# A change to a kernel

A Trainium2 kernel in Tile for eight cores. Each change is traced through the code before it is run; then its result is given, and at the end why.

## The inputs

From the reference program:

~~~python
kernel_name = 'mk_vit_tower_d1_tok_img256_r4_be659f'
~~~

The reference program's inputs, by name, type and shape, before any split over the cores:

~~~text
x: bfloat16 [16, 64, 128, 64]
L0_tok_W: bfloat16 [64, 1152]
L0_attn_Wk: bfloat16 [64, 64]
L0_attn_Wq: bfloat16 [64, 64]
L0_attn_Wv: bfloat16 [64, 64]
L0_attn_Wlr: bfloat16 [64, 1]
L0_attn_blr: bfloat16 [1]
L0_attn_Ws: bfloat16 [2, 64, 64]
L0_attn_bs: bfloat16 [2, 64]
L0_ffn_gate_w: bfloat16 [64, 16]
L0_ffn_gate_b: bfloat16 [16]
L0_ffn_w1: bfloat16 [16, 64, 128]
L0_ffn_w2: bfloat16 [16, 64, 128]
L0_ffn_w3: bfloat16 [16, 128, 64]
~~~

## The kernel

This version passes the check below.

~~~python
import math
import ml_dtypes
import numpy as np
from concourse import mybir
BF = mybir.dt.bfloat16
F16 = mybir.dt.float16
F32 = mybir.dt.float32
ACT = mybir.ActivationFunctionType
OP = mybir.AluOpType
ENG = mybir.EngineType
LR = 0.001
WD = 0.01
EPS_ADAM = 1e-8
LN_EPS = 1e-5
GSCALE = (2.0 / 64.0) * 0.1 * 0.5
NE = 16
NU = 2 * NE
NSEL = 4
def input_shard_spec():
    return {"x": (("core_a", "core_b", "hbm"), None, None, None)}
C_ID, C_CEN, C_J, C_DFT, C_TIE, C_END = 0, 128, 256, 384, 400, 416
def _consts():
    c = np.zeros((128, C_END), np.float32)
    c[:, C_ID : C_ID + 128] = np.eye(128)
    blk = np.kron(np.eye(2), np.ones((64, 64))) / 64.0
    c[:, C_CEN : C_CEN + 128] = np.eye(128) - blk
    c[:, C_J : C_J + 128] = blk
    for g in range(2):
        for f in range(9):
            for p in range(16):
                ang = 2.0 * math.pi * f * p / 16.0
                c[64 * g + f, C_DFT + p] = math.cos(ang) / 4.0
                c[64 * g + 9 + f, C_DFT + p] = -math.sin(ang) / 4.0
    c[:, C_TIE : C_TIE + 16] = -np.arange(16) * 2.0**-20
    return c.astype(np.float16)
def _sel():
    c = np.zeros((32, NSEL, 128), np.float32)
    for e in range(NSEL):
        for b in range(2):
            c[16 * b + e, e, 64 * b : 64 * b + 64] = 1.0
    return c.reshape(32, -1).astype(np.float16)
def kernel(tc, ins, outs):
    nc = tc.nc
    out = outs[0]
    x = ins["x"]
    W = ins["L0_tok_W"]
    Ws = ins["L0_attn_Ws"]
    consts_d = nc.inline_tensor(_consts(), name="consts_tab")
    sel_d = nc.inline_tensor(_sel(), name="sel_tab")
    V, S, P, T = nc.vector, nc.scalar, nc.gpsimd, nc.tensor
    H = [slice(0, 512), slice(512, 1024)]
    HALF = [slice(0, 64), slice(64, 128)]
    with (
        tc.sbuf_pool(name="const", bufs=1) as cp,
        tc.sbuf_pool(name="work", bufs=1) as wp,
        tc.sbuf_pool(name="rot", bufs=2) as rp,
        tc.manual_schedule(engines={ENG.PE, ENG.Activation, ENG.DVE, ENG.Pool}),
    ):
        def ct(shape, name, dt=BF):
            return cp.tile(shape, dt, name=name)
        wt = ct([128, 32, 64], "wt")
        cst = ct([128, C_END], "cst", F16)
        S.dma_start(out=cst[:], in_=consts_d[:, :])
        for g in range(2):
            nc.sync.dma_start(
                out=wt[64 * g : 64 * g + 18, :, :],
                in_=W[32 * g : 32 * g + 32, :].rearrange("d (r c) -> r d c", c=64),
            )
        xt = ct([128, 136, 64], "xt")
        xv = x.rearrange("b c t v -> (b c) t v")
        cuts = [0, 40, 72, 104, 128]
        for a, b in zip(cuts[:-1], cuts[1:]):
            nc.sync.dma_start(out=xt[:, a:b, :], in_=xv[:, a:b, :])
        wc = ct([128, 5, 64], "wc")
        wlr = ct([128, 1], "wlr")
        bsc = ct([128, 2], "bsc")
        blr = ct([128, 1], "blr")
        gw = ct([128, 16], "gw")
        gb = ct([128, 16], "gb")
        for b in range(2):
            S.dma_start(out=wc[HALF[b], 0, :], in_=ins["L0_attn_Wk"][:, :])
        S.preload_act_table_set("natural_log_exp_and_others")
        bdw = ct([128, 5, 128], "bdw")
        junk = ct([128, 512], "junk")
        V.memset(junk[:].bitcast(mybir.dt.uint32), 0)
        P.memset(bdw[:], 0.0)
        for b in range(2):
            P.dma_start(out=wc[HALF[b], 3:5, :], in_=Ws.rearrange("l d e -> d l e"))
        for b in range(2):
            P.dma_start(out=wlr[HALF[b], :], in_=ins["L0_attn_Wlr"][:, :])
        for b in range(2):
            P.dma_start(out=wc[HALF[b], 2, :], in_=ins["L0_attn_Wv"][:, :])
        for b in range(2):
            P.dma_start(out=wc[HALF[b], 1, :], in_=ins["L0_attn_Wq"][:, :])
        for b in range(2):
            P.dma_start(out=bsc[HALF[b], :], in_=ins["L0_attn_bs"].rearrange("l d -> d l"))
        P.dma_start(
            out=blr[:], in_=ins["L0_attn_blr"].rearrange("(a o) -> a o", a=1).to_broadcast([128, 1])
        )
        for b in range(2):
            P.dma_start(out=gw[HALF[b], :], in_=ins["L0_ffn_gate_w"][:, :])
        P.dma_start(
            out=gb[:],
            in_=ins["L0_ffn_gate_b"].rearrange("(a e) -> a e", a=1).to_broadcast([128, 16]),
        )
        w1t = ct([128, NE, 128], "w1t")
        w2t = ct([128, NE, 128], "w2t")
        w3t = ct([128, NE, 64], "w3t")
        selt = ct([32, NSEL, 128], "selt", F16)
        def late_loads():
            P.dma_start(out=selt[:], in_=sel_d[:, :].rearrange("q (e m) -> q e m", m=128))
            for t, n in ((w1t, "L0_ffn_w1"), (w2t, "L0_ffn_w2")):
                for b in range(2):
                    P.dma_start(out=t[HALF[b], :, :], in_=ins[n].rearrange("e d h -> d e h"))
            P.dma_start(out=w3t[:], in_=ins["L0_ffn_w3"].rearrange("e h o -> h e o"))
        ident = cst[:, C_ID : C_ID + 128]
        cen = cst[:, C_CEN : C_CEN + 128]
        jmat = cst[:, C_J : C_J + 128]
        epsc = ct([128, 1], "epsc", F32)
        V.memset(epsc[:], LN_EPS)
        identb = ct([128, 128], "identb")
        V.tensor_copy(out=identb[:], in_=ident)
        nj = ct([128, 128], "nj")
        V.tensor_scalar_mul(out=nj[:], in0=jmat, scalar1=-1.0)
        i2 = ct([64, 128], "i2")
        V.tensor_copy(out=i2[:, 0:64], in_=ident[0:64, 0:64])
        V.tensor_copy(out=i2[:, 64:128], in_=ident[0:64, 0:64])
        weff = ct([128, 16, 64], "weff", F16)
        WkW1 = ct([128, 128], "WkW1")
        W2T = ct([128, 128], "W2T")
        WkT = ct([128, 128], "WkT")
        h16 = wp.tile([128, 1024], F16, name="h16")
        xn = wp.tile([128, 1024], F16, name="xn")
        q16 = wp.tile([128, 1024], F16, name="q16")
        qlo = wp.tile([128, 1024], F16, name="qlo")
        xq = wp.tile([128, 1024], F16, name="xq")
        s1q = wp.tile([128, 1024], F16, name="s1q")
        s2q = wp.tile([128, 1024], F16, name="s2q")
        hhi = wp.tile([128, 1024], F16, name="hhi")
        hlo = wp.tile([128, 1024], F16, name="hlo")
        xn2 = wp.tile([128, 1024], BF, name="xn2")
        with tc.psum_pool(name="pacc", bufs=1) as pacc:
            acc = [pacc.tile([128, 512], F32, name=f"acc{n}") for n in range(2)]
            with tc.psum_pool(name="pw", bufs=1) as pw:
                wps = pw.tile([128, 2, 512], F32, name="wps", tag="wps")
                warm = pw.tile([128, 512], F32, name="warm")
                for _ in range(9):
                    T.matmul(warm[:], lhsT=junk[:, 0:128], rhs=junk[:], start=True, stop=True)
                for g in range(2):
                    for d in range(32):
                        for b in range(2):
                            T.matmul(
                                wps[HALF[b], g, 16 * d : 16 * d + 16],
                                lhsT=wt[64 * g : 64 * g + 18, d, :],
                                rhs=cst[64 * g : 64 * g + 18, C_DFT : C_DFT + 16],
                                start=True,
                                stop=True,
                                tile_position=(64 * g, 64 * b),
                            )
                for _ in range(3):
                    T.matmul(warm[:], lhsT=junk[:, 0:128], rhs=junk[:], start=True, stop=True)
                for g in range(2):
                    ps = slice(8 * g, 8 * g + 8)
                    src = wps[:].rearrange("q g (d p) -> q g d p", p=16)[:, :, :, ps]
                    dst = weff[:, ps, :].rearrange("q p (g d) -> q g d p", g=2)
                    if g == 0:
                        V.tensor_copy(out=dst, in_=src)
                    else:
                        S.activation(out=dst, in_=src, func=ACT.Copy)
                def stage1(*qs, ps=range(16)):
                    for p in ps:
                        for b in range(2):
                            for q in qs:
                                n, k = divmod(q, 2)
                                o = 1 - b if n == 1 else b
                                t0 = 32 * q + p
                                T.matmul(
                                    acc[n][HALF[o], 256 * k : 256 * k + 256],
                                    lhsT=weff[HALF[b], p, :],
                                    rhs=xt[HALF[b], t0 : t0 + 25 : 8, :],
                                    start=(p == 0 and k == 0),
                                    stop=(p == 15),
                                    tile_position=(64 * b, 64 * o),
                                    skip_group_check=True,
                                )
                stage1(0)
                for b in range(2):
                    P.tensor_copy(out=bdw[HALF[b], :, HALF[b]], in_=wc[HALF[b], :, :])
                Wk, Wq, Wv, W1, W2 = (bdw[:, i, :] for i in range(5))
                wkv = ct([128, 128], "wkv", F16)
                P.tensor_sub(out=wkv[:], in0=Wk, in1=Wv)
                wlr_rep = ct([128, 128], "wlr_rep")
                P.memset(wlr_rep[:], 0.0)
                for b in range(2):
                    P.tensor_copy(
                        out=wlr_rep[HALF[b], HALF[b]], in_=wlr[HALF[b], :].to_broadcast([64, 64])
                    )
                bcol = ct([128, 2], "bcol", F32)
                P.tensor_copy(out=bcol[:], in_=bsc[:])
                hbcol = ct([128, 2], "hbcol", F32)
                P.tensor_scalar_mul(out=hbcol[:], in0=bsc[:], scalar1=0.5)
                hblr = ct([128, 1], "hblr", F32)
                P.tensor_scalar_mul(out=hblr[:], in0=blr[:], scalar1=0.5)
                late_loads()
                nbd = ct([128, 2, 128], "nbd", F16)
                P.memset(nbd[:], 0.0)
                k_tm = wp.tile([128, 8, 2, 65], BF, name="k_tm")
                x1_tm = wp.tile([128, 8, 2, 65], BF, name="x1_tm")
                P.memset(k_tm[:, :, :, 64:65], 1.0)
                P.memset(x1_tm[:, :, :, 64:65], 1.0)
                wdec = ct([128, 2, 65], "wdec", F32)
                P.tensor_scalar_mul(out=wdec[:, :, 0:64], in0=wc[:, 3:5, :], scalar1=1.0 - LR * WD)
                P.tensor_scalar_mul(out=wdec[:, :, 64], in0=bsc[:], scalar1=1.0 - LR * WD)
                bdg = ct([128, 32], "bdg")
                P.memset(bdg[:], 0.0)
                for b in range(2):
                    P.tensor_copy(out=bdg[HALF[b], 16 * b : 16 * b + 16], in_=gw[HALF[b], :])
                gbias = ct([128, 16], "gbias", F32)
                P.tensor_add(out=gbias[:], in0=gb[:], in1=cst[:, C_TIE : C_TIE + 16])
                def spin(t, k):
                    for _ in range(k):
                        T.matmul(t[:], lhsT=junk[:, 0:128], rhs=junk[:], start=True, stop=True)
                def center(n):
                    T.matmul(
                        acc[n][:], lhsT=nj[:], rhs=h16[:, H[n]], start=False, stop=True,
                        skip_group_check=True,
                    )
                    t = rp.tile([128, 512], F16, name="sq")
                    S.activation(out=t[:], in_=acc[n][:], func=ACT.Square)
                    return t
                def rstd(pv):
                    lv = rp.tile([128, 512], F32, name="lv")
                    S.activation(out=lv[:], in_=pv[:], func=ACT.Ln, bias=epsc[:])
                    rs = rp.tile([128, 512], F32, name="rs")
                    S.activation(out=rs[:], in_=lv[:], func=ACT.Exp, scale=-0.5)
                    return rs
                stage1(1, 2)
                V.tensor_copy(
                    out=xt[:, 128:136, :], in_=xt[:, 127:128, :].to_broadcast([128, 8, 64])
                )
                S.activation(out=h16[:, H[0]], in_=acc[0][:], func=ACT.Copy)
                stage1(3, ps=range(8))
                sq0 = center(0)
                stage1(3, ps=range(8, 13))
                pv0 = pw.tile([128, 512], F32, name="pv0")
                T.matmul(pv0[:], lhsT=jmat, rhs=sq0[:], start=True, stop=True)
                rs = rstd(pv0)
                stage1(3, ps=range(13, 16))
                V.tensor_copy(out=h16[:, H[1]], in_=acc[1][:])
                V.tensor_mul(out=xn[:, H[0]], in0=acc[0][:], in1=rs[:])
                tp = pw.tile([128, 2, 128], BF, name="tp", tag="warm")
                T.transpose(tp[:, 0, :], Wk, identb)
                T.transpose(tp[:, 1, :], W2, identb)
                kk = pw.tile([128, 128], F32, name="kk")
                V.tensor_copy(out=WkT[:], in_=tp[:, 0, :])
                V.tensor_copy(out=W2T[:], in_=tp[:, 1, :])
                T.matmul(kk[:], lhsT=WkT[:], rhs=W1, start=True, stop=True)
                V.tensor_copy(out=WkW1[:], in_=kk[:])
                warm2 = pw.tile([128, 512], F32, name="warm2", tag="wps")
                sq1 = center(1)
                spin(warm2, 2)
                pv1 = pw.tile([128, 512], F32, name="pv1", tag="pv0")
                T.matmul(pv1[:], lhsT=jmat, rhs=sq1[:], start=True, stop=True)
                spin(warm2, 4)
                rs = rstd(pv1)
                S.preload_act_table_set("silu_and_others")
                V.tensor_mul(out=xn[:, H[1]], in0=acc[1][:], in1=rs[:])
            with tc.psum_pool(name="pp", bufs=6) as pp:
                def mm(name, dt=F32):
                    if dt == BF:
                        return pp.tile([128, 8, 128], BF, name=name, tag="mm")
                    return pp.tile([128, 512], F32, name=name, tag="mm")
                x1 = wp.tile([128, 1024], BF, name="x1")
                gg = wp.tile([128, 1024], BF, name="gg")
                da1 = wp.tile([128, 1024], BF, name="da1")
                da2 = wp.tile([128, 1024], BF, name="da2")
                da1_tm = wp.tile([128, 8, 128], BF, name="da1_tm")
                da2_tm = wp.tile([128, 8, 128], BF, name="da2_tm")
                def two(name):
                    return [rp.tile([128, 512], BF, name=name) for _ in range(2)]
                s1, s2, th, d1, d2 = map(two, ("s1", "s2", "th", "d1", "d2"))
                def f_a1(n):
                    t = mm("a1")
                    T.matmul(t[:], lhsT=WkW1[:], rhs=xn[:, H[n]], start=True, stop=True)
                    return t
                def fwd1(n):
                    a1 = f_a1(n)
                    pk = mm("pk")
                    T.matmul(pk[:], lhsT=Wk, rhs=xn[:, H[n]], start=True, stop=True)
                    S.activation(out=s1[n][:], in_=a1[:], func=ACT.Silu, bias=bcol[:, 0:1])
                    V.tensor_add(out=x1[:, H[n]], in0=pk[:], in1=s1[n][:])
                def alr(n):
                    pl = mm("pl")
                    T.matmul(pl[:], lhsT=wlr_rep[:], rhs=xn[:, H[n]], start=True, stop=True)
                    S.activation(out=th[n][:], in_=pl[:], func=ACT.Tanh, bias=hblr[:], scale=0.5)
                def fwd2(n):
                    a2 = mm("a2")
                    T.matmul(a2[:], lhsT=W2, rhs=x1[:, H[n]], start=True, stop=True)
                    S.activation(out=s2[n][:], in_=a2[:], func=ACT.Silu, bias=bcol[:, 1:2])
                    return a2
                def dsilu(out_, a_, l):
                    S.activation(
                        out=out_[:], in_=a_[:], func=ACT.Derivative_silu, bias=bcol[:, l : l + 1]
                    )
                def ktm(n):
                    kt = mm("kt")
                    for j in range(4):
                        T.matmul(
                            kt[:, 128 * j : 128 * j + 128],
                            lhsT=xn[:, 512 * n + 128 * j : 512 * n + 128 * j + 128],
                            rhs=Wk, start=True, stop=True,
                        )
                    o, i = (
                        k_tm[:, 4 * n : 4 * n + 4, :, 0:64],
                        kt[:].rearrange("q (j b d) -> q j b d", j=4, b=2),
                    )
                    if n == 0:
                        V.tensor_copy(out=o, in_=i)
                    else:
                        S.activation(out=o, in_=i, func=ACT.Copy)
                def pe_tr(src, n, name):
                    t = mm(name, BF)
                    for j in range(4):
                        T.transpose(
                            t[:, j, :], src[:, 512 * n + 128 * j : 512 * n + 128 * j + 128], identb
                        )
                    return t
                pes = []
                def err_a(n):
                    pe = mm("pe")
                    pes.append(pe)
                    T.matmul(pe[:], lhsT=wkv[:], rhs=xn[:, H[n]], start=True, stop=False)
                    T.matmul(pe[:], lhsT=identb, rhs=s1[n][:], start=False, stop=False)
                def err_b(n):
                    T.matmul(pes[n][:], lhsT=identb, rhs=s2[n][:], start=False, stop=True)
                    V.scalar_tensor_tensor(
                        out=gg[:, H[n]], in0=th[n][:], scalar=1.0, in1=pes[n][:],
                        op0=OP.add, op1=OP.mult,
                    )
                def x1tm(n):
                    t = pe_tr(x1, n, "xtr")
                    V.tensor_copy(
                        out=x1_tm[:, 4 * n : 4 * n + 4, :, 0:64],
                        in_=t[:, 0:4, :].rearrange("q j (b d) -> q j b d", b=2),
                    )
                def back1(n):
                    pd = mm("pd")
                    T.matmul(pd[:], lhsT=identb, rhs=gg[:, H[n]], start=True, stop=False)
                    T.matmul(pd[:], lhsT=W2T[:], rhs=da2[:, H[n]], start=False, stop=True)
                    V.tensor_mul(out=da1[:, H[n]], in0=pd[:], in1=d1[n][:])
                mine = wp.tile([64, 2, 65], BF, name="mine")
                def grad(l, xx, dd):
                    pg = mm("pg")
                    for i in range(16):
                        j, b = divmod(i, 2)
                        T.matmul(
                            pg[0:64, 0:65], lhsT=dd[:, j, HALF[b]], rhs=xx[:, j, b, :],
                            start=(i == 0), stop=(i == 15),
                        )
                    V.tensor_copy(out=mine[:, l, :], in_=pg[0:64, 0:65])
                fwd1(0)
                fwd1(1)
                alr(0)
                err_a(0)
                alr(1)
                a2_0 = fwd2(0)
                a2_1 = fwd2(1)
                S.preload_act_table_set("derivative_silu_and_others")
                err_a(1)
                err_b(0)
                err_b(1)
                dsilu(d2[0], a2_0, 1)
                dsilu(d2[1], a2_1, 1)
                x1tm(0)
                x1tm(1)
                ktm(0)
                a1 = f_a1(0)
                dsilu(d1[0], a1, 0)
                V.tensor_mul(out=da2[:, H[0]], in0=gg[:, H[0]], in1=d2[0][:])
                a1 = f_a1(1)
                dsilu(d1[1], a1, 0)
                ktm(1)
                V.tensor_mul(out=da2[:, H[1]], in0=gg[:, H[1]], in1=d2[1][:])
                back1(0)
                back1(1)
                tt = [pe_tr(da2, 0, "tda"), pe_tr(da2, 1, "tda")]
                for n in range(2):
                    S.activation(
                        out=da2_tm[:, 4 * n : 4 * n + 4, :], in_=tt[n][:, 0:4, :], func=ACT.Copy
                    )
                tt = [pe_tr(da1, 0, "tda"), pe_tr(da1, 1, "tda")]
                for n in range(2):
                    V.tensor_copy(out=da1_tm[:, 4 * n : 4 * n + 4, :], in_=tt[n][:, 0:4, :])
                grad(1, x1_tm, da2_tm)
                grad(0, k_tm, da1_tm)
                S.preload_act_table_set("silu_and_others")
                every = wp.tile([64, 8, 130], BF, name="every")
                with tc.collective(
                    replica_groups=[list(range(8))], shared_outs=[every[:]], sems=1
                ) as cc:
                    (recv,) = cc.sems
                    inc = cc.remote_dma_broadcast_einops(
                        every[:], mine[:].rearrange("p l c -> p (l c)"), remote_sem=recv,
                        repeat="R p f -> S p R f",
                    )
                    cc.wait_inc(recv, inc, acquire=[every[:]])
                pqs = []
                for n in range(2):
                    pq = mm("pq")
                    pqs.append(pq)
                    T.matmul(pq[:], lhsT=Wq, rhs=xn[:, H[n]], start=True, stop=True)
                    S.activation(out=q16[:, H[n]], in_=pq[:], func=ACT.Copy)
                    V.tensor_sub(out=qlo[:, H[n]], in0=pq[:], in1=q16[:, H[n]])
                def spinm(k):
                    t = mm("warm")
                    spin(t, k)
                spinm(2)
                nb = wp.tile([128, 2], F32, name="nb")
                for l in range(2):
                    pgs = mm("pgs")
                    for r in range(8):
                        for b in range(2):
                            T.matmul(
                                pgs[HALF[b], 0:64],
                                lhsT=every[:, r, 65 * l : 65 * l + 64],
                                rhs=identb[0:64, 0:64],
                                start=(r == 0), stop=(r == 7),
                            )
                    for r in range(8):
                        T.matmul(
                            pgs[:, 64:65], lhsT=i2[:], rhs=every[:, r, 65 * l + 64 : 65 * l + 65],
                            start=(r == 0), stop=(r == 7),
                        )
                    gab = rp.tile([128, 65], F32, name="gab")
                    S.activation(out=gab[:], in_=pgs[:, 0:65], func=ACT.Abs)
                    V.tensor_scalar_add(out=gab[:], in0=gab[:], scalar1=EPS_ADAM / GSCALE)
                    V.reciprocal(out=gab[:], in_=gab[:])
                    gs = rp.tile([128, 65], F32, name="gs")
                    V.tensor_mul(out=gs[:], in0=pgs[:, 0:65], in1=gab[:])
                    for b in range(2):
                        s_ = HALF[b]
                        V.scalar_tensor_tensor(
                            out=nbd[s_, l, s_], in0=gs[s_, 0:64], scalar=-LR,
                            in1=wdec[s_, l, 0:64], op0=OP.mult, op1=OP.add,
                        )
                    V.scalar_tensor_tensor(
                        out=nb[:, l : l + 1], in0=gs[:, 64:65], scalar=-LR,
                        in1=wdec[:, l, 64:65], op0=OP.mult, op1=OP.add,
                    )
                def r1(n):
                    a1 = mm("qa1")
                    T.matmul(a1[:], lhsT=nbd[:, 0, :], rhs=q16[:, H[n]], start=True, stop=True)
                    S.activation(out=s1q[:, H[n]], in_=a1[:], func=ACT.Silu, bias=nb[:, 0:1])
                    V.tensor_add(out=xq[:, H[n]], in0=q16[:, H[n]], in1=s1q[:, H[n]])
                def r2(n):
                    a2 = mm("qa2")
                    T.matmul(a2[:], lhsT=nbd[:, 1, :], rhs=xq[:, H[n]], start=True, stop=True)
                    S.activation(out=s2q[:, H[n]], in_=a2[:], func=ACT.Silu, bias=nb[:, 1:2])
                for t in (q16, qlo):
                    for n in range(2):
                        T.matmul(
                            acc[n][:], lhsT=cen, rhs=t[:, H[n]], start=False, stop=True,
                            skip_group_check=True,
                        )
                r1(0)
                r1(1)
                spinm(2)
                r2(0)
                r2(1)
                for t in (s1q, s2q):
                    for n in range(2):
                        T.matmul(
                            acc[n][:], lhsT=cen, rhs=t[:, H[n]], start=False, stop=True,
                            skip_group_check=True,
                        )
                S.preload_act_table_set("natural_log_exp_and_others")
                sqs = []
                for n in range(2):
                    sq2 = rp.tile([128, 512], F16, name="sq")
                    sqs.append(sq2)
                    S.activation(out=sq2[:], in_=acc[n][:], func=ACT.Square)
                for n in range(2):
                    V.tensor_copy(out=hhi[:, H[n]], in_=acc[n][:])
                    V.tensor_sub(out=hlo[:, H[n]], in0=acc[n][:], in1=hhi[:, H[n]])
            with tc.psum_pool(name="pm", bufs=3) as pm:
                def pair(name):
                    return pm.tile([128, 2, 512], F32, name=name, tag="pair")
                got = cp.tile([128, 2, 8, 512], BF, name="got")
                dispb = [cp.tile([128, NE, 512], BF, name=f"dispb{n}") for n in range(2)]
                sls, xss, hids = {}, {}, {}
                def m_sel(e):
                    db = pacc.tile([128, 512], F32, name="db", tag="acc1")
                    T.matmul(db[:], lhsT=selt[:, e, :], rhs=dT[:, H[0]], start=True, stop=True)
                    xs = rp.tile([128, 512], BF, name="xs", bufs=6)
                    V.tensor_mul(out=xs[:], in0=xn2[:, H[0]], in1=db[:])
                    xss[e] = xs
                def m_h1(u):
                    c, e = divmod(u, NE)
                    t = pair("h1")
                    for b in range(2):
                        T.matmul(
                            t[:, b, :], lhsT=w1t[HALF[b], e, :], rhs=xn2[HALF[b], H[c]],
                            start=True, stop=True,
                        )
                    sl = rp.tile([128, 2, 512], BF, name="sl", bufs=6)
                    S.activation(out=sl[:], in_=t[:], func=ACT.Silu)
                    sls[u] = sl
                def m_xs(u):
                    c, e = divmod(u, NE)
                    xs = rp.tile([128, 512], BF, name="xs", bufs=6)
                    P.tensor_mul(out=xs[:], in0=xn2[:, H[c]], in1=dispb[c][:, e, :])
                    xss[u] = xs
                def m_h2(u):
                    c, e = divmod(u, NE)
                    t = pair("h2")
                    for b in range(2):
                        T.matmul(
                            t[:, b, :], lhsT=w2t[HALF[b], e, :], rhs=xss[u][HALF[b], :],
                            start=True, stop=True,
                        )
                    hid = rp.tile([128, 2, 512], BF, name="hid", bufs=6)
                    V.tensor_mul(out=hid[:], in0=t[:], in1=sls[u][:])
                    hids[u] = hid
                def m_w3(u):
                    c, e = divmod(u, NE)
                    for b in range(2):
                        T.matmul(
                            y[c][HALF[b], :], lhsT=w3t[:, e, :], rhs=hids[u][:, b, :],
                            start=False, stop=(e == NE - 1), skip_group_check=True,
                        )
                def m_res(c):
                    for i, t in enumerate((h16, q16, s1q, s2q)):
                        T.matmul(
                            y[c][:], lhsT=ident, rhs=t[:, H[c]], start=(i == 0), stop=False,
                            skip_group_check=True,
                        )
                def finish(c):
                    yb = rp.tile([128, 512], BF, name="yb")
                    S.activation(
                        out=yb[:].rearrange("q (j jj v) -> q jj j v", j=4, jj=2),
                        in_=y[c][:].rearrange("q (jj j v) -> q jj j v", jj=2, j=4), func=ACT.Copy,
                    )
                    pz = pacc.tile([128, 4, 128], BF, name=f"pz{c}", tag=f"acc{c}")
                    for j in range(4):
                        T.transpose(pz[:, j, :], yb[:, 128 * j : 128 * j + 128], identb)
                    yt = wp.tile([128, 2, 4, 64], BF, name=f"yt{c}")
                    pzv = pz[:].rearrange("q j (b d) -> q b j d", b=2)
                    if c == 0:
                        V.tensor_copy(out=yt[:], in_=pzv)
                    else:
                        for b in range(2):
                            V.tensor_copy(out=yt[:, b], in_=pzv[:, 1 - b])
                    with tc.collective(
                        replica_groups=[list(range(8))], shared_outs=[got[:, c, :, :]], sems=1
                    ) as cc:
                        (recv,) = cc.sems
                        inc = cc.remote_dma_broadcast_einops(
                            got[:, c, :, :], yt[:].rearrange("q b j d -> q (b j d)"),
                            remote_sem=recv, repeat="R p f -> S p R f",
                        )
                        cc.wait_inc(recv, inc, acquire=[got[:, c, :, :]])
                    ov = out.rearrange("rb (v h jj j) d -> h jj v rb (j d)", v=64, h=2, jj=2)
                    for jj in range(2):
                        nc.sync.dma_start(
                            out=ov[c, jj],
                            in_=got[HALF[jj], c, :, :].rearrange("v r (b f) -> v (r b) f", b=2),
                        )
                pv = pair("pv")
                lg = pair("lg")
                wrm = pair("wrm")
                def junkmm(t, k):
                    for _ in range(k):
                        T.matmul(t, lhsT=junk[:, 0:128], rhs=junk[:], start=True, stop=True)
                for n in range(2):
                    for j in range(4):
                        k = 4 * n + j
                        T.matmul(
                            lg[:, 1, 2 * k : 2 * k + 2],
                            lhsT=sqs[n][:, 128 * j : 128 * j + 128],
                            rhs=cst[:, C_J : C_J + 128 : 64], start=True, stop=True,
                        )
                    T.matmul(pv[:, n, :], lhsT=jmat, rhs=sqs[n][:], start=True, stop=True)
                for n in range(2):
                    for k in range(4 * n, 4 * n + 4):
                        for i, t in enumerate((hhi, hlo)):
                            T.matmul(
                                wrm[:, n, 32 * k : 32 * k + 32],
                                lhsT=t[:, 128 * k : 128 * k + 128],
                                rhs=bdg[:], start=(i == 0), stop=(i == 1),
                            )
                def gt(name, k, dt=F32):
                    return [wp.tile([128, 8, k], dt, name=f"{name}{n}") for n in range(2)]
                L, top, z, ez = gt("L", 16), gt("top", 8), gt("z", 17), gt("ez", 18, BF)
                msk, rd, disp = gt("msk", 16, BF), gt("rd", 1), gt("disp", 16, BF)
                lt = wp.tile([128, 16], F32, name="lt")
                rt = wp.tile([128, 16], F32, name="rt")
                S.activation(out=lt[:], in_=lg[:, 1, 0:16], func=ACT.Ln, bias=epsc[:])
                S.activation(out=rt[:], in_=lt[:], func=ACT.Exp, scale=-0.5)
                lv2 = wp.tile([128, 2, 512], F32, name="lv2")
                rs2 = wp.tile([128, 2, 512], F32, name="rs2")
                S.activation(out=lv2[:], in_=pv[:], func=ACT.Ln, bias=epsc[:])
                S.activation(out=rs2[:], in_=lv2[:], func=ACT.Exp, scale=-0.5)
                bc = lambda t: t.to_broadcast([128, 8, 16])
                def g_top(n):
                    V.tensor_tensor(
                        out=L[n][:],
                        in0=wrm[:, n, 128 * n : 128 * n + 128].rearrange("q (g e) -> q g e", e=16),
                        in1=bc(rt[:, 8 * n : 8 * n + 8].unsqueeze(2)), op=OP.mult,
                    )
                    V.tensor_tensor(
                        out=L[n][:], in0=L[n][:], in1=bc(gbias[:].unsqueeze(1)), op=OP.add
                    )
                    for g in range(8):
                        V.max(out=top[n][:, g, :], in_=L[n][:, g, :])
                    V.tensor_tensor(
                        out=z[n][:, :, 0:16], in0=L[n][:], in1=bc(top[n][:, :, 0:1]),
                        op=OP.subtract,
                    )
                    V.tensor_sub(out=z[n][:, :, 16], in0=top[n][:, :, 1], in1=top[n][:, :, 0])
                    S.activation(out=ez[n][:, :, 0:17], in_=z[n][:], func=ACT.Exp)
                    V.tensor_tensor(
                        out=msk[n][:], in0=L[n][:], in1=bc(top[n][:, :, 1:2]), op=OP.is_ge
                    )
                def g_disp(n):
                    V.tensor_scalar_add(out=rd[n][:], in0=ez[n][:, :, 16:17], scalar1=1.0)
                    V.reciprocal(out=rd[n][:], in_=rd[n][:])
                    V.tensor_mul(out=msk[n][:], in0=msk[n][:], in1=ez[n][:, :, 0:16])
                    V.tensor_mul(out=disp[n][:], in0=msk[n][:], in1=bc(rd[n][:]))
                pdt = pair("pdt")[:, 0, :].bitcast(BF).rearrange("q (k t) -> q k t", k=8)
                dT = wp.tile([32, 1024], BF, name="dT")
                dT_d = nc.dram_tensor("dT_scratch", [32, 1024], BF)
                def g_tr(n):
                    for k in range(4):
                        T.transpose(
                            pdt[0:32, 4 * n + k, :],
                            disp[n][:, 2 * k : 2 * k + 2, :].rearrange("q b e -> q (b e)"), identb,
                        )
                def g_dma(n):
                    V.tensor_copy(
                        out=dT[:, H[n]],
                        in_=pdt[0:32, 4 * n : 4 * n + 4, :].rearrange("q k t -> q (k t)"),
                    )
                    nc.sync.dma_start(out=dT_d[:, H[n]], in_=dT[:, H[n]])
                    cut = [NSEL, 8, 12, 16] if n == 0 else [0, 4, 8, 12, 16]
                    for e0, e1 in zip(cut[:-1], cut[1:]):
                        for b in range(2):
                            nc.sync.dma_start(
                                out=dispb[n][HALF[b], e0:e1, :],
                                in_=dT_d[16 * b + e0 : 16 * b + e1, H[n]]
                                .unsqueeze(0)
                                .to_broadcast([64, e1 - e0, 512]),
                            )
                def g_xn(n):
                    V.tensor_mul(out=xn2[:, H[n]], in0=acc[n][:], in1=rs2[:, n, :])
                junkmm(lg[:, 0, :], 10)
                g_top(0)
                g_top(1)
                S.preload_act_table_set("silu_and_others")
                g_disp(0)
                g_tr(0)
                g_xn(0)
                m_h1(0)
                junkmm(lg[:, 0, :], 2)
                m_h1(1)
                g_dma(0)
                g_xn(1)
                g_disp(1)
                y = [pacc.tile([128, 512], F32, name="y0", tag="acc0"), None]
                m_sel(0)
                m_res(0)
                g_tr(1)
                g_dma(1)
                m_sel(1)
                m_h2(0)
                m_sel(2)
                for u in range(NU):
                    if NSEL <= u + 4 < NU:
                        m_xs(u + 4)
                    if u + 2 < NU:
                        m_h1(u + 2)
                    if u + 1 < NU:
                        m_h2(u + 1)
                    if u + 3 < NSEL:
                        m_sel(u + 3)
                    if u == NE:
                        y[1] = pacc.tile([128, 512], F32, name="y1", tag="acc1")
                        m_res(1)
                    if u >= 2:
                        m_w3(u - 2)
                    if u - 2 == NE - 1:
                        finish(0)
                m_w3(NU - 2)
                m_w3(NU - 1)
                finish(1)
~~~

## The check

Each version is built for the chip and then run in the instruction-level simulator with its race detector on. The run must end, and the outputs must be finite and agree with the reference within bounds. A version can fail by a data race, a semaphore race, a deadlock, NaN or inf, wrong values, a read of memory that it has not written, or a refusal by the build. The simulator fills memory that was never written with NaN and refuses most reads of bytes that still belong to an earlier tile. Tile gives a tile its slot at its first write; tiles of one tag take their slots in the order in which the code first writes them, while other ready work may be reordered; a deadlock over slots is found when the kernel is built. The race detector takes semaphore waits and drains, with what follows from them, as order. Queue order serves between TensorE's matmuls and transposes, except in the row-tile case below; on another engine it does not order a compute instruction's write after an earlier compute instruction's read, whatever the distance. It also counts as data races, when nothing orders them, two engines on one PSUM bank and 32-partition quadrant, reads included; two matmuls from different row tiles of one tiling mode into one bank and quadrant; and two Pool instructions in which different Q7 cores both read or both write the same 16 partitions, the cores being counted from each operand's start partition. A wait on an engine's compute instruction covers its earlier compute instructions. Most reads of SBUF or PSUM bytes last written under another tensor's name are refused, padding included.

## Change 1, to the kernel above

~~~diff
--- before.py
+++ after.py
@@ -142,7 +142,7 @@
         with tc.psum_pool(name="pacc", bufs=1) as pacc:
             acc = [pacc.tile([128, 512], F32, name=f"acc{n}") for n in range(2)]
             with tc.psum_pool(name="pw", bufs=1) as pw:
-                wps = pw.tile([128, 2, 512], F32, name="wps", tag="wps")
+                wps = [pw.tile([128, 512], F32, name=f"wps{g}") for g in range(2)]
                 warm = pw.tile([128, 512], F32, name="warm")
                 for _ in range(9):
                     T.matmul(warm[:], lhsT=junk[:, 0:128], rhs=junk[:], start=True, stop=True)
@@ -150,7 +150,7 @@
                     for d in range(32):
                         for b in range(2):
                             T.matmul(
-                                wps[HALF[b], g, 16 * d : 16 * d + 16],
+                                wps[g][HALF[b], 16 * d : 16 * d + 16],
                                 lhsT=wt[64 * g : 64 * g + 18, d, :],
                                 rhs=cst[64 * g : 64 * g + 18, C_DFT : C_DFT + 16],
                                 start=True,
@@ -160,9 +160,8 @@
                 for _ in range(3):
                     T.matmul(warm[:], lhsT=junk[:, 0:128], rhs=junk[:], start=True, stop=True)
                 for g in range(2):
-                    ps = slice(8 * g, 8 * g + 8)
-                    src = wps[:].rearrange("q g (d p) -> q g d p", p=16)[:, :, :, ps]
-                    dst = weff[:, ps, :].rearrange("q p (g d) -> q g d p", g=2)
+                    src = wps[g][:].rearrange("q (d p) -> q d p", p=16)
+                    dst = weff[:, :, 32 * g : 32 * g + 32].rearrange("q p d -> q d p")
                     if g == 0:
                         V.tensor_copy(out=dst, in_=src)
                     else:
@@ -239,7 +238,15 @@
                     out=xt[:, 128:136, :], in_=xt[:, 127:128, :].to_broadcast([128, 8, 64])
                 )
                 S.activation(out=h16[:, H[0]], in_=acc[0][:], func=ACT.Copy)
+                tp = pw.tile([128, 2, 128], BF, name="tp", tag="wps1")
+                T.transpose(tp[:, 0, :], Wk, identb)
+                T.transpose(tp[:, 1, :], W2, identb)
+                kk = pw.tile([128, 128], F32, name="kk")
+                V.tensor_copy(out=WkT[:], in_=tp[:, 0, :])
+                V.tensor_copy(out=W2T[:], in_=tp[:, 1, :])
                 stage1(3, ps=range(8))
+                T.matmul(kk[:], lhsT=WkT[:], rhs=W1, start=True, stop=True)
+                V.tensor_copy(out=WkW1[:], in_=kk[:])
                 sq0 = center(0)
                 stage1(3, ps=range(8, 13))
                 pv0 = pw.tile([128, 512], F32, name="pv0")
@@ -248,15 +255,7 @@
                 stage1(3, ps=range(13, 16))
                 V.tensor_copy(out=h16[:, H[1]], in_=acc[1][:])
                 V.tensor_mul(out=xn[:, H[0]], in0=acc[0][:], in1=rs[:])
-                tp = pw.tile([128, 2, 128], BF, name="tp", tag="warm")
-                T.transpose(tp[:, 0, :], Wk, identb)
-                T.transpose(tp[:, 1, :], W2, identb)
-                kk = pw.tile([128, 128], F32, name="kk")
-                V.tensor_copy(out=WkT[:], in_=tp[:, 0, :])
-                V.tensor_copy(out=W2T[:], in_=tp[:, 1, :])
-                T.matmul(kk[:], lhsT=WkT[:], rhs=W1, start=True, stop=True)
-                V.tensor_copy(out=WkW1[:], in_=kk[:])
-                warm2 = pw.tile([128, 512], F32, name="warm2", tag="wps")
+                warm2 = pw.tile([128, 512], F32, name="warm2", tag="wps0")
                 sq1 = center(1)
                 spin(warm2, 2)
                 pv1 = pw.tile([128, 512], F32, name="pv1", tag="pv0")
@@ -310,14 +309,10 @@
                             lhsT=xn[:, 512 * n + 128 * j : 512 * n + 128 * j + 128],
                             rhs=Wk, start=True, stop=True,
                         )
-                    o, i = (
-                        k_tm[:, 4 * n : 4 * n + 4, :, 0:64],
-                        kt[:].rearrange("q (j b d) -> q j b d", j=4, b=2),
-                    )
-                    if n == 0:
-                        V.tensor_copy(out=o, in_=i)
-                    else:
-                        S.activation(out=o, in_=i, func=ACT.Copy)
+                    V.tensor_copy(
+                        out=k_tm[:, 4 * n : 4 * n + 4, :, 0:64],
+                        in_=kt[:].rearrange("q (j b d) -> q j b d", j=4, b=2),
+                    )
                 def pe_tr(src, n, name):
                     t = mm(name, BF)
                     for j in range(4):
@@ -364,33 +359,37 @@
                 err_a(0)
                 alr(1)
                 a2_0 = fwd2(0)
+                ktm(0)
                 a2_1 = fwd2(1)
                 S.preload_act_table_set("derivative_silu_and_others")
+                ktm(1)
                 err_a(1)
                 err_b(0)
                 err_b(1)
                 dsilu(d2[0], a2_0, 1)
                 dsilu(d2[1], a2_1, 1)
                 x1tm(0)
-                x1tm(1)
-                ktm(0)
                 a1 = f_a1(0)
                 dsilu(d1[0], a1, 0)
                 V.tensor_mul(out=da2[:, H[0]], in0=gg[:, H[0]], in1=d2[0][:])
                 a1 = f_a1(1)
                 dsilu(d1[1], a1, 0)
-                ktm(1)
+                x1tm(1)
                 V.tensor_mul(out=da2[:, H[1]], in0=gg[:, H[1]], in1=d2[1][:])
+                def da2tm(n):
+                    t = pe_tr(da2, n, "tda")
+                    S.activation(
+                        out=da2_tm[:, 4 * n : 4 * n + 4, :], in_=t[:, 0:4, :], func=ACT.Copy
+                    )
+                def da1tm(n):
+                    t = pe_tr(da1, n, "tda")
+                    V.tensor_copy(out=da1_tm[:, 4 * n : 4 * n + 4, :], in_=t[:, 0:4, :])
                 back1(0)
+                da2tm(0)
                 back1(1)
-                tt = [pe_tr(da2, 0, "tda"), pe_tr(da2, 1, "tda")]
-                for n in range(2):
-                    S.activation(
-                        out=da2_tm[:, 4 * n : 4 * n + 4, :], in_=tt[n][:, 0:4, :], func=ACT.Copy
-                    )
-                tt = [pe_tr(da1, 0, "tda"), pe_tr(da1, 1, "tda")]
-                for n in range(2):
-                    V.tensor_copy(out=da1_tm[:, 4 * n : 4 * n + 4, :], in_=tt[n][:, 0:4, :])
+                da2tm(1)
+                da1tm(0)
+                da1tm(1)
                 grad(1, x1_tm, da2_tm)
                 grad(0, k_tm, da1_tm)
                 S.preload_act_table_set("silu_and_others")
@@ -479,20 +478,22 @@
                     sq2 = rp.tile([128, 512], F16, name="sq")
                     sqs.append(sq2)
                     S.activation(out=sq2[:], in_=acc[n][:], func=ACT.Square)
-                for n in range(2):
-                    V.tensor_copy(out=hhi[:, H[n]], in_=acc[n][:])
-                    V.tensor_sub(out=hlo[:, H[n]], in0=acc[n][:], in1=hhi[:, H[n]])
+                    V.tensor_copy(out=hhi[:, H[1 - n]], in_=acc[1 - n][:])
+                V.tensor_sub(out=hlo[:, H[0]], in0=acc[0][:], in1=hhi[:, H[0]])
             with tc.psum_pool(name="pm", bufs=3) as pm:
                 def pair(name):
                     return pm.tile([128, 2, 512], F32, name=name, tag="pair")
                 got = cp.tile([128, 2, 8, 512], BF, name="got")
                 dispb = [cp.tile([128, NE, 512], BF, name=f"dispb{n}") for n in range(2)]
                 sls, xss, hids = {}, {}, {}
+                dbs = {}
                 def m_sel(e):
-                    db = pacc.tile([128, 512], F32, name="db", tag="acc1")
-                    T.matmul(db[:], lhsT=selt[:, e, :], rhs=dT[:, H[0]], start=True, stop=True)
+                    if e % 2 == 0:
+                        dbs[0] = pair("db")
+                    db = dbs[0][:, e % 2, :]
+                    T.matmul(db, lhsT=selt[:, e, :], rhs=dT[:, H[0]], start=True, stop=True)
                     xs = rp.tile([128, 512], BF, name="xs", bufs=6)
-                    V.tensor_mul(out=xs[:], in0=xn2[:, H[0]], in1=db[:])
+                    V.tensor_mul(out=xs[:], in0=xn2[:, H[0]], in1=db)
                     xss[e] = xs
                 def m_h1(u):
                     c, e = divmod(u, NE)
@@ -580,7 +581,7 @@
                             rhs=cst[:, C_J : C_J + 128 : 64], start=True, stop=True,
                         )
                     T.matmul(pv[:, n, :], lhsT=jmat, rhs=sqs[n][:], start=True, stop=True)
-                for n in range(2):
+                def g_log(n):
                     for k in range(4 * n, 4 * n + 4):
                         for i, t in enumerate((hhi, hlo)):
                             T.matmul(
@@ -588,10 +589,15 @@
                                 lhsT=t[:, 128 * k : 128 * k + 128],
                                 rhs=bdg[:], start=(i == 0), stop=(i == 1),
                             )
+                g_log(0)
                 def gt(name, k, dt=F32):
                     return [wp.tile([128, 8, k], dt, name=f"{name}{n}") for n in range(2)]
-                L, top, z, ez = gt("L", 16), gt("top", 8), gt("z", 17), gt("ez", 18, BF)
-                msk, rd, disp = gt("msk", 16, BF), gt("rd", 1), gt("disp", 16, BF)
+                L, top, msk, disp = gt("L", 16), gt("top", 8), gt("msk", 16, BF), gt("disp", 16, BF)
+                z = wp.tile([128, 8, 17], F32, name="z")
+                ez = wp.tile([128, 8, 18], BF, name="ez")
+                rd = wp.tile([128, 8, 1], F32, name="rd")
+                dm, th2, w2nd = (wp.tile([128, 8, 1], F32, name=k) for k in ("dm", "th2", "w2nd"))
+                msk1 = wp.tile([128, 8, 16], BF, name="msk1")
                 lt = wp.tile([128, 16], F32, name="lt")
                 rt = wp.tile([128, 16], F32, name="rt")
                 S.activation(out=lt[:], in_=lg[:, 1, 0:16], func=ACT.Ln, bias=epsc[:])
@@ -612,33 +618,51 @@
                     )
                     for g in range(8):
                         V.max(out=top[n][:, g, :], in_=L[n][:, g, :])
+                def g_exp0():
                     V.tensor_tensor(
-                        out=z[n][:, :, 0:16], in0=L[n][:], in1=bc(top[n][:, :, 0:1]),
-                        op=OP.subtract,
-                    )
-                    V.tensor_sub(out=z[n][:, :, 16], in0=top[n][:, :, 1], in1=top[n][:, :, 0])
-                    S.activation(out=ez[n][:, :, 0:17], in_=z[n][:], func=ACT.Exp)
+                        out=z[:, :, 0:16], in0=L[0][:], in1=bc(top[0][:, :, 0:1]), op=OP.subtract
+                    )
+                    V.tensor_sub(out=z[:, :, 16], in0=top[0][:, :, 1], in1=top[0][:, :, 0])
+                    S.activation(out=ez[:, :, 0:17], in_=z[:], func=ACT.Exp)
                     V.tensor_tensor(
-                        out=msk[n][:], in0=L[n][:], in1=bc(top[n][:, :, 1:2]), op=OP.is_ge
-                    )
-                def g_disp(n):
-                    V.tensor_scalar_add(out=rd[n][:], in0=ez[n][:, :, 16:17], scalar1=1.0)
-                    V.reciprocal(out=rd[n][:], in_=rd[n][:])
-                    V.tensor_mul(out=msk[n][:], in0=msk[n][:], in1=ez[n][:, :, 0:16])
-                    V.tensor_mul(out=disp[n][:], in0=msk[n][:], in1=bc(rd[n][:]))
-                pdt = pair("pdt")[:, 0, :].bitcast(BF).rearrange("q (k t) -> q k t", k=8)
+                        out=msk[0][:], in0=L[0][:], in1=bc(top[0][:, :, 1:2]), op=OP.is_ge
+                    )
+                def g_disp0():
+                    V.tensor_scalar_add(out=rd[:], in0=ez[:, :, 16:17], scalar1=1.0)
+                    V.reciprocal(out=rd[:], in_=rd[:])
+                    V.tensor_mul(out=msk[0][:], in0=msk[0][:], in1=ez[:, :, 0:16])
+                    V.tensor_mul(out=disp[0][:], in0=msk[0][:], in1=bc(rd[:]))
+                def g_tanh1():
+                    V.tensor_sub(out=dm[:], in0=top[1][:, :, 0:1], in1=top[1][:, :, 1:2])
+                    S.activation(out=th2[:], in_=dm[:], func=ACT.Tanh, scale=0.5)
+                    V.tensor_tensor(
+                        out=msk[1][:], in0=L[1][:], in1=bc(top[1][:, :, 1:2]), op=OP.is_ge
+                    )
+                    V.tensor_tensor(
+                        out=msk1[:], in0=L[1][:], in1=bc(top[1][:, :, 0:1]), op=OP.is_ge
+                    )
+                def g_disp1():
+                    V.tensor_scalar(
+                        out=w2nd[:], in0=th2[:], scalar1=-0.5, scalar2=0.5, op0=OP.mult, op1=OP.add
+                    )
+                    V.tensor_mul(out=msk[1][:], in0=msk[1][:], in1=bc(w2nd[:]))
+                    V.tensor_mul(out=msk1[:], in0=msk1[:], in1=bc(th2[:]))
+                    V.tensor_add(out=disp[1][:], in0=msk[1][:], in1=msk1[:])
+                def pdt_view(t):
+                    return t.bitcast(BF).rearrange("q (k t) -> q k t", k=8)
+                pdt = [pdt_view(pair("pdt")[:, 0, :]), None]
                 dT = wp.tile([32, 1024], BF, name="dT")
                 dT_d = nc.dram_tensor("dT_scratch", [32, 1024], BF)
                 def g_tr(n):
                     for k in range(4):
                         T.transpose(
-                            pdt[0:32, 4 * n + k, :],
+                            pdt[n][0:32, k, :],
                             disp[n][:, 2 * k : 2 * k + 2, :].rearrange("q b e -> q (b e)"), identb,
                         )
                 def g_dma(n):
                     V.tensor_copy(
                         out=dT[:, H[n]],
-                        in_=pdt[0:32, 4 * n : 4 * n + 4, :].rearrange("q k t -> q (k t)"),
+                        in_=pdt[n][0:32, 0:4, :].rearrange("q k t -> q (k t)"),
                     )
                     nc.sync.dma_start(out=dT_d[:, H[n]], in_=dT[:, H[n]])
                     cut = [NSEL, 8, 12, 16] if n == 0 else [0, 4, 8, 12, 16]
@@ -652,36 +676,45 @@
                             )
                 def g_xn(n):
                     V.tensor_mul(out=xn2[:, H[n]], in0=acc[n][:], in1=rs2[:, n, :])
-                junkmm(lg[:, 0, :], 10)
                 g_top(0)
-                g_top(1)
+                g_exp0()
                 S.preload_act_table_set("silu_and_others")
-                g_disp(0)
+                V.tensor_sub(out=hlo[:, H[1]], in0=acc[1][:], in1=hhi[:, H[1]])
+                g_disp0()
+                junkmm(lg[:, 0, :], 5)
                 g_tr(0)
                 g_xn(0)
                 m_h1(0)
-                junkmm(lg[:, 0, :], 2)
+                g_dma(0)
+                g_log(1)
                 m_h1(1)
-                g_dma(0)
-                g_xn(1)
-                g_disp(1)
-                y = [pacc.tile([128, 512], F32, name="y0", tag="acc0"), None]
+                g_top(1)
                 m_sel(0)
-                m_res(0)
-                g_tr(1)
-                g_dma(1)
                 m_sel(1)
                 m_h2(0)
+                y = [pacc.tile([128, 512], F32, name="y0", tag="acc0"), None]
+                m_res(0)
+                m_h1(2)
                 m_sel(2)
+                m_sel(3)
+                m_h2(1)
+                g_tanh1()
                 for u in range(NU):
                     if NSEL <= u + 4 < NU:
                         m_xs(u + 4)
-                    if u + 2 < NU:
+                    if 3 <= u + 2 < NU:
                         m_h1(u + 2)
-                    if u + 1 < NU:
+                    if 2 <= u + 1 < NU:
                         m_h2(u + 1)
-                    if u + 3 < NSEL:
-                        m_sel(u + 3)
+                    if u == 1:
+                        g_xn(1)
+                        g_disp1()
+                        pdt[1] = pdt_view(
+                            pacc.tile([128, 512], F32, name="pdt1", tag="acc1")[:]
+                        )
+                        g_tr(1)
+                    if u == 2:
+                        g_dma(1)
                     if u == NE:
                         y[1] = pacc.tile([128, 512], F32, name="y1", tag="acc1")
                         m_res(1)
~~~

### Trace

1. The diff, in order.
- `wps` becomes two one-bank tiles, tags `wps0` and `wps1`; `weff` is filled by channel halves, not tap halves.
- `tp`/`kk`/`WkW1` move ahead of and into `stage1(3)`; `tp` takes tag `wps1`, `warm2` takes `wps0`.
- `ktm` copies on Vector only and runs earlier; `x1tm`, `da2tm` and `da1tm` are reordered (tag `mm`, 6 slots).
- `hhi` copies swap halves against the Squares; `hlo` half 1 moves into the gate.
- `m_sel` uses a `pair` tile per two experts (3 slots) instead of `acc1`.
- `wrm` is filled by `g_log(0)` and a later `g_log(1)`; chunk 1 gating uses Tanh; `pdt[1]` lives in tag `acc1`.
- The prologue and the first loop trips are rescheduled.

2. `wps`. Are banks and indices still right? g=0 writes `wps[0]` from row tile 0 and g=1 writes `wps[1]` from row tile 64, so no bank sees both row tiles. Column 16d+p viewed as `q d p` is [128,32,16]; `dst` is `weff[:, p, 32g+d]`, the same element as the old mapping. Vector reads one bank, Scalar the other. The `weff` runs are disjoint, and every `stage1` matmul reads both halves, so it waits for both writers. Bank count: wps0, wps1, warm, kk, pv0 is 5, plus 2 for acc, total 7 of 8.

3. `tp` in tag `wps1`. Its first write follows Scalar's copy out of `wps[1]`, and that copy was needed by `stage1(0)` already. Both transposes come from `bdw`, written earlier by Pool. PE then runs `stage1(3, ps=range(8))` and waits for `WkT` at `kk`; Vector's `WkT` copy depends only on the transposes and the earlier `xt` copy. `W1` is a view of `bdw`. `acc[0]` is still copied to `h16` before `center(0)` changes it. No cycle.

4. Tag `mm`. First writes: a1, pk, a1, pk, pl, pe0, pl, a2_0, kt0, a2_1, kt1, pe1. pe1 is the twelfth; with strict rotation over 6 it would want pe0's slot, and pe0 is finished only by `err_b(0)`, after `err_a(1)` on PE. Is that a deadlock? The language allocates from a free pool, and the earlier code confirms it: there lg, pv, wrm, pdt were first written with 3 slots while `junkmm(lg[:, 0, :], 2)` came after `g_tr(0)`, which rotation would have locked. At pe1 the tiles that PE must still come back to, or that later Scalar work holds, are pe0, a2_0 and a2_1. The other three drain through Scalar Silu/Tanh and Vector copies that need no later PE work. It closes.

5. The rest of the backward pass. Vector order: kt0, kt1, gg0, gg1, xtr0, da2 half 0, xtr1, da2 half 1, da1 half 0, da1 half 1, then the `da1_tm` copies. PE order: err_b twice, xtr0, a1, a1, xtr1, pd0, tda0, pd1, tda1, two da1 transposes. Each waiting PE item needs only earlier Vector or Scalar items: pd0 needs `da2` half 0, and tda0 is drained by Scalar after the dsilu calls. `k_tm` column 64 is still Pool's memset of 1.0.

6. `hhi`/`hlo`. Trip n=0: Scalar squares acc0 while Vector copies acc1; n=1 swaps them. Tile's same-bank tracking orders each crossing. `hlo` half 0 follows `hhi` half 0; half 1 is written by Vector before `g_disp0`, with `hhi[:, H[1]]` done since trip 0, and before `g_log(1)` reads it. acc1 is still unreleased, because `g_xn(1)` reads it later.

7. Tag `pair`. First writes: lg, pv, wrm, pdt0, h1(0), h1(1), db, h2(0), h1(2), db, h2(1). lg's last use, `junkmm(..., 5)`, precedes `g_tr(0)`, and pv is drained by the Ln, so pdt0 and h1(0) take those slots. wrm is held until `g_top(1)`. h1(1) needs pdt0 drained by `g_dma(0)` or h1(0) drained by Silu; both precede. db takes the other one. h2(0) can take wrm's slot after `g_top(1)`, which on Vector precedes the `m_sel` multiplies and needs only `g_log(1)`, earlier on PE. h1(2) waits for h1(1), db or h2(0), all drained without further PE work: `m_sel(1)` is written before `m_h2(0)`. Could `m_sel(1)`'s write collide with Vector's read of `m_sel(0)`? They are separate banks, `e % 2`.

8. Row tiles on reused slots. h1/h2 write bank b from row tile 64b, and `m_sel` has K=32 at row 0. Between occupants every bank's consumer reads and is waited on, covering the matmuls behind it. lg bank 0 has no reader, but its junk matmuls use the full array and the next occupant is ordered on the PE queue; the earlier schedule reused it likewise.

9. Loop trips. u=0: `m_xs(4)` only; h1(0..2), h2(0..1) and sel 0..3 are done. u=1: m_xs(5), h1(3), h2(2), `g_xn(1)`, `g_disp1`, `g_tr(1)`. u=2: m_xs(6), h1(4), h2(3), `g_dma(1)`, m_w3(0). So no unit is skipped or repeated. xs 6 needs the slot of xs 0, freed by h2(0). Live `hid` before w3(0): four of six. u=12: m_xs(16) reads `dispb[1]` and `xn2` half 1, loaded from u=2 and written at u=1. The last trips match the old conditions.

10. `pdt[1]` in `acc1`. acc1's later readers (Square, hhi, hlo, `g_xn(1)`) all precede `g_tr(1)`. The bitcast of [128,512] fp32 gives 8 blocks of 128; blocks 0..3 on 32 partitions are written and exactly those are read. `y[1]` at u=16 follows `g_dma(1)`'s read and starts with `start=True`. `y[0]` follows `g_xn(0)`.

11. Gate arithmetic. With d = top1−top2 and th = tanh(d/2): `w2nd` = 0.5−0.5·th is the second weight; the top element gets w2nd + th = (1+th)/2, equal to 1/(1+e^−d). Tanh runs while `silu_and_others` is set, as `alr` does. `th2` waits for `dm`, earlier on Vector than `g_disp1`. All operands are SBUF; `z`, `ez`, `rd` shrink to one copy, so space falls.

12. No fault is found. The riskiest new access is pe1's slot with pe0 open, closed by allocation from the free pool and by the kt copies draining independently. Next is `pdt[1]` in `acc1`, closed by `g_xn(1)` standing before `g_tr(1)`. The forecast is a pass.

Verdict before the run: it passes the check (chance of passing: 87 in 100).

### Result

The version deadlocked.

~~~text
concourse.bass_interp.DeadlockException: Deadlock detected!
Tile msk1_844 (needed by I-958, InstTensorTensor from kernel.py::641) is waiting for a slot of tag 'msk1' (without tag= or offset=, a tile's tag is its name) of pool 'work' (bufs=1); all of that tag's slots are held by msk1_835.
Tile xs_1035 (needed by I-1036, InstTensorTensor from kernel.py::512) is waiting for a slot of tag 'xs' (without tag= or offset=, a tile's tag is its name) of pool 'rot' (bufs=6); all of that tag's slots are held by xs_1007, xs_1021, xs_948, xs_959, xs_961, xs_983.
If the tiles on a line above must be live at the same time, raise bufs= for their tag or give some of them another tag.
Core 0, ins I-972, InstTensorTensor from kernel.py::523 deadlocked waiting for instruction I-958, InstTensorTensor from kernel.py::641 to start in instruction I-972
Core 0, ins I-973, InstTensorTensor from kernel.py::678 deadlocked waiting for instruction I-972, InstTensorTensor from kernel.py::523 to start in instruction I-973
Core 0, ins I-974, InstTensorScalarPtr from kernel.py::645 deadlocked waiting for instruction I-973, InstTensorTensor from kernel.py::678 to start in instruction I-974
Core 0, ins I-975, InstTensorTensor from kernel.py::648 deadlocked waiting for instruction I-974, InstTensorScalarPtr from kernel.py::645 to complete in instruction I-975
Core 0, ins I-976, InstTensorTensor from kernel.py::649 deadlocked waiting for instruction I-958, InstTensorTensor from kernel.py::641 to complete in instruction I-976
Core 0, ins I-976, InstTensorTensor from kernel.py::649 deadlocked waiting for instruction I-975, InstTensorTensor from kernel.py::648 to start in instruction I-976
Core 0, ins I-977, InstTensorTensor from kernel.py::650 deadlocked waiting for instruction I-976, InstTensorTensor from kernel.py::649 to complete in instruction I-977
[cut]
~~~

## Trying a fix

The message says that tile `msk1_844` waits for the single slot of tag `msk1` in pool `work`, held by `msk1_835`. No `tag=` is given, so the name is the tag. `gt("msk", 16, BF)` names its second tile `f"{name}{n}"` = `msk1`, and the added `msk1 = wp.tile(..., name="msk1")` repeats it. In `g_tanh1`, `msk[1]` takes the slot; I-958 (line 641) then needs it for the new mask. But `msk[1]` is still used by I-976 and I-977, behind I-958 on Vector. I-972, the `hid` product of `m_h2(2)`, stalls too. So `disp[1]` is missing, `g_tr(1)` holds PE before `m_h2(3)`, and `m_xs(9)` (I-1036) waits for unit 3's `xs_948`. Both masks must live together, so a distinct name suffices. The other names from `gt` clash with none. The message is cut after I-977.

~~~diff
--- before.py
+++ after.py
@@ -598,5 +598,5 @@
                 rd = wp.tile([128, 8, 1], F32, name="rd")
                 dm, th2, w2nd = (wp.tile([128, 8, 1], F32, name=k) for k in ("dm", "th2", "w2nd"))
-                msk1 = wp.tile([128, 8, 16], BF, name="msk1")
+                msk1 = wp.tile([128, 8, 16], BF, name="msk_first")
                 lt = wp.tile([128, 16], F32, name="lt")
                 rt = wp.tile([128, 16], F32, name="rt")
~~~

With a tag of its own, the new mask can be written beside `msk[1]`, Vector reaches `g_disp1`, PE passes `g_tr(1)`, and `m_h2(3)` frees the `xs` slot. The extra slot is 8·16·2 = 256 bytes per partition, less than the second `z`, `ez` and `rd` gave back. The main risk is a race or a value fault after I-958 that the deadlock hid, such as around `pdt[1]`; the traced order there holds, so a pass is likely. Chance of passing: 85 in 100.

The patched version passed the check.

The run confirms that the tag name was the fault and that no second one lay behind it for the check; the patched version was not run on a chip. The patch cures the fault: it gives one tile its own slot, adds no order and gives up no part of the change, only 256 bytes per partition. One detail of the text before the run was wrong: the instructions behind I-958 that use `msk[1]` are I-975 (line 648) and I-977 (line 650), while I-976 (line 649) uses only the new mask, which is why it waits for I-958 to complete. That PE stops at `g_tr(1)` is read from the code, not from a printed line. No other place needs mending.

## Why change 1 failed

Without `tag=` or `offset=`, a tile's `name=` is its tag, whatever Python variable holds it, and a tag with one slot (`bufs=1`) serves one live tile. The second tile gets the slot only after the last use of the first, so a use of the first that also needs the second closes a cycle. Before the change `gt` alone made a tile of that name, so its tag had one occupant.

On a chip. The build stops while the instructions are being ordered, so no program exists and nothing reaches a chip.

The trace in hindsight. Step 11 is where the deciding check was left out: "All operands are SBUF; `z`, `ez`, `rd` shrink to one copy, so space falls." Those words hold, but the step checked the gate's arithmetic and memory, not the tags of the new `wp` tiles. Step 1 also listed tags for PSUM pools only. Nowhere does the trace ask whether the new Python variable gets a slot of its own; expanding the formatted names of `gt` would have answered that before any run.

Step 12's "No fault is found" therefore does not hold. Step 9 went through `g_disp1` in trip u=1 without asking whether its two masks could be live together. The slot accounting of steps 4 and 7 is not contradicted: the patched version leaves those lines unchanged and passes.

To carry over. When a change adds a tile without `tag=`, expand every formatted name in that pool and look for an equal name or tag; tiles that share one deadlock when more of them must be live together than the tag has slots, which with `bufs=1` means two.
